# A change to a kernel

A Trainium2 kernel in Tile for eight cores. Each change is traced through the code before it is run; then its result is given, and at the end why.

## The inputs

From the reference program:

~~~python
kernel_name = 'mk_metaformer_d1_conv_nchw384_0df0a3'
~~~

The reference program's inputs, by name, type and shape, before any split over the cores:

~~~text
x: bfloat16 [8, 384, 32, 32]
L0_conv_qkv_w: bfloat16 [384, 1152]
L0_conv_qkv_b: bfloat16 [1152]
L0_conv_proj_w: bfloat16 [384, 384]
L0_conv_proj_b: bfloat16 [384]
L0_conv_mlp_w1: bfloat16 [2, 192]
L0_conv_mlp_b1: bfloat16 [192]
L0_conv_mlp_w2: bfloat16 [192, 8]
L0_conv_mlp_b2: bfloat16 [8]
L0_ffn_W1: bfloat16 [1536, 384]
L0_ffn_b1: bfloat16 [1536]
L0_ffn_W2: bfloat16 [384, 1536]
L0_ffn_b2: bfloat16 [384]
~~~

## The kernel

This version passes the check below. Lines that stand in the diff are not repeated here, as marked.

~~~python
# ... lines 1 to 18 stand in the diff
    qkv_w, qkv_b = ins["L0_conv_qkv_w"], ins["L0_conv_qkv_b"]
    proj_w, proj_b = ins["L0_conv_proj_w"], ins["L0_conv_proj_b"]
    mw1, mb1, mw2 = ins["L0_conv_mlp_w1"], ins["L0_conv_mlp_b1"], ins["L0_conv_mlp_w2"]
# ... lines 22 to 123 stand in the diff
        nc.vector.tensor_copy(gr4[:], gr[:].unsqueeze(1).broadcast_to([1, 4, 32]))
        tp2 = psM.tile([128, 512], F, name="tp2", tag="mi")
        nc.tensor.matmul(tp2[:, 0:1], lhsT=fl(gr4[:]), rhs=onesf[0:1, 0:1], start=True, stop=True)
# ... lines 127 to 288 stand in the diff
            else:
# ... lines 290 to 329 stand in the diff
~~~

## The check

Each version is built for the chip and then run in the instruction-level simulator with its race detector on. The run must end, and the outputs must be finite and agree with the reference within bounds. A version can fail by a data race, a semaphore race, a deadlock, NaN or inf, wrong values, a read of memory that it has not written, or a refusal by the build. The simulator fills memory that was never written with NaN and refuses most reads of bytes that still belong to an earlier tile. Tile gives a tile its slot at its first write; tiles of one tag take their slots in the order in which the code first writes them, while other ready work may be reordered; a deadlock over slots is found when the kernel is built.

## Change 1, to the kernel above

~~~diff
--- before.py
+++ after.py
@@ -1,18 +1,25 @@
 from contextlib import ExitStack
+import ml_dtypes
 import numpy as np
 import concourse.bass as bass
 from concourse import mybir
-from concourse.masks import make_identity
+from concourse.libnrt import PhysicalAddress, get_dma_mask_from_physical, logical_to_physical_core_id
 F = mybir.dt.float32
 B = mybir.dt.bfloat16
 ACT = mybir.ActivationFunctionType
 ALU = mybir.AluOpType
 AX = mybir.AxisListType
+ET = mybir.EngineType
 LIM = 127.99999
+SC = 48.0 ** -0.5
 def input_shard_spec():
     return {"x": (("core_a", "core_b", "hbm"), None, None, None)}
 def fl(ap):
     return ap.rearrange("p a b -> p (a b)")
+def _consts():
+    u, cc = np.meshgrid(31.0 - np.arange(63), 31.0 - np.arange(64), indexing="ij")
+    rel = np.stack([u.reshape(-1), cc.reshape(-1)]).astype(ml_dtypes.bfloat16)
+    return rel
 def kernel(tc, ins, outs):
     nc = tc.nc
     x = ins["x"]
@@ -22,102 +29,152 @@
     W1, b1, W2, b2 = ins["L0_ffn_W1"], ins["L0_ffn_b1"], ins["L0_ffn_W2"], ins["L0_ffn_b2"]
     egrid = nc.dram_tensor("egrid", [8, 4032], B)
     pidm = nc.inline_tensor(np.array([[1.0]] * 5 + [[0.0]] * 3, dtype=np.float32), "ffnmask")
+    reld = nc.inline_tensor(_consts(), "reltab")
+    idd = nc.inline_tensor(np.eye(128, dtype=np.float32), "ident")
     pid = nc.sync.partition_id()
     with tc.sbuf_pool(name="c", bufs=1) as c, tc.sbuf_pool(name="w", bufs=2) as w, \
-            tc.psum_pool(name="s", bufs=2) as psS, tc.psum_pool(name="pv", bufs=1) as psV, \
+            tc.psum_pool(name="s", bufs=2) as psS, tc.psum_pool(name="pv", bufs=2) as psV, \
             tc.psum_pool(name="mi", bufs=2) as psM, ExitStack() as st:
         early = st.enter_context(ExitStack())
         ep = early.enter_context(tc.sbuf_pool(name="early", bufs=1))
+        rel = ep.tile([2, 4032], B, name="rel")
+        nc.sync.dma_start(out=rel[:], in_=reld[:, :])
+        w1s = c.tile([2, 192], B, name="w1s")
+        nc.scalar.dma_start(out=w1s[:], in_=mw1[:, :])
+        mbb = c.tile([128, 2], B, name="mbb")
+        nc.scalar.dma_start(out=mbb[:, 0:1], in_=mb1[0:128].unsqueeze(1))
+        for e in range(2):
+            nc.scalar.dma_start(out=mbb[64 * e:64 * e + 64, 1:2], in_=mb1[128:192].unsqueeze(1))
         xt = c.tile([128, 3, 1024], B, name="xt")
-        nc.sync.dma_start(out=xt[:], in_=x[0].rearrange("(k p) h w -> p k (h w)", p=128))
-        w1s = c.tile([33, 192], B, name="w1s")
-        nc.vector.memset(w1s[:], 0.0)
-        nc.scalar.dma_start(out=w1s[0:1], in_=mw1[0:1, :])
-        nc.scalar.dma_start(out=w1s[32:33], in_=mw1[1:2, :])
-        mb1b = c.tile([96, 2], B, name="mb1b")
-        nc.scalar.dma_start(out=mb1b[:], in_=mb1[:].rearrange("(k p) -> p k", p=96))
-        mb1f = c.tile([96, 2], F, name="mb1f")
-        nc.vector.tensor_copy(mb1f[:], mb1b[:])
-        w2b = c.tile([96, 2, 8], B, name="w2b")
-        nc.scalar.dma_start(out=w2b[:], in_=mw2[:, :].rearrange("(k p) h -> p k h", p=96))
-        w2f = c.tile([96, 2, 32], F, name="w2f")
-        nc.vector.memset(w2f[:], 0.0)
-        nc.vector.tensor_copy(w2f[:, :, 0:8], w2b[:])
-        wqk = c.tile([128, 3, 2, 8, 64], B, name="wqk")
-        nc.gpsimd.memset(wqk[:], 0.0)
-        for k in range(3):
-            for t in range(2):
-                nc.sync.dma_start(
-                    out=wqk[:, k, t, :, 0:48],
-                    in_=qkv_w[k * 128:(k + 1) * 128, t * 384:(t + 1) * 384].rearrange("p (h d) -> p h d", d=48))
-        wv = c.tile([128, 3, 384], B, name="wv")
-        nc.sync.dma_start(out=wv[:], in_=qkv_w[:, 768:1152].rearrange("(k p) n -> p k n", p=128))
+        xv = x[0].rearrange("(k p) h w -> p k (h w)", p=128)
+        for n in range(2):
+            nc.sync.dma_start(out=xt[:, :, n * 512:(n + 1) * 512], in_=xv[:, :, n * 512:(n + 1) * 512])
+        idf = c.tile([128, 128], F, name="idf")
+        nc.scalar.dma_start(out=idf[:], in_=idd[:, :])
+        wraw = c.tile([128, 3, 1152], B, name="wraw")
+        wqv = qkv_w[:, :].rearrange("(k p) n -> p k n", p=128)
+        nc.sync.dma_start(out=wraw[:], in_=wqv)
+        w2b = c.tile([128, 3, 8], B, name="w2b")
+        nc.vector.memset(w2b[:], 0.0)
+        nc.scalar.dma_start(out=w2b[:, 0], in_=mw2[0:128, :])
+        nc.scalar.dma_start(out=w2b[0:64, 1], in_=mw2[128:192, :])
+        nc.scalar.dma_start(out=w2b[64:128, 2], in_=mw2[128:192, :])
         bqb = c.tile([128, 4], B, name="bqb")
         nc.vector.memset(bqb[:], 0.0)
         for hh in range(2):
             nc.scalar.dma_start(
                 out=bqb[hh * 64:hh * 64 + 48, :],
                 in_=qkv_b[0:384].rearrange("(j e d) -> e d j", e=2, d=48)[hh])
+        bv = c.tile([1, 384], B, name="bv")
+        nc.scalar.dma_start(out=bv[:], in_=qkv_b[768:1152].unsqueeze(0))
+        small = c.tile([128, 18], B, name="small")
+        nc.scalar.dma_start(out=small[:, 0:3], in_=proj_b[:].rearrange("(k p) -> p k", p=128))
+        nc.scalar.dma_start(out=small[:, 3:6], in_=b2[:].rearrange("(k p) -> p k", p=128))
+        nc.scalar.dma_start(out=small[:, 6:18], in_=b1[:].rearrange("(k p) -> p k", p=128))
+        msk = c.tile([128, 1], F, name="msk")
+        nc.sync.dma_start(out=msk[:], in_=pidm[bass.ds(pid, 1), :].broadcast_to([128, 1]))
+        w1t = c.tile([128, 3, 1536], B, name="w1t")
+        nc.sync.dma_start_transpose(out=w1t[:], in_=W1[:, :])
+        w2t = c.tile([128, 12, 384], B, name="w2t")
+        nc.sync.dma_start_transpose(out=w2t[:], in_=W2[:, :])
+        ones = c.tile([128, 128], B, name="ones")
+        nc.vector.memset(ones[:], 1.0)
+        onesf = c.tile([1, 128], F, name="onesf")
+        nc.vector.memset(onesf[:], 1.0)
+        mbf = c.tile([128, 2], F, name="mbf")
+        nc.vector.tensor_copy(mbf[:], mbb[:])
+        hidA = ep.tile([128, 4, 1008], F, name="hidA")
+        hidB = ep.tile([128, 2, 1008], F, name="hidB")
+        for n in range(4):
+            ps = psS.tile([128, 2, 512], F, name="ps", tag="s")
+            for m in range(2):
+                nc.tensor.matmul(ps[:, m, 0:504], lhsT=w1s[:, 0:128],
+                                 rhs=rel[:, n * 1008 + m * 504:n * 1008 + m * 504 + 504], start=True, stop=True)
+            nc.scalar.activation(hidA[:, n].rearrange("p (m f) -> p m f", m=2),
+                                 ps[:, :, 0:504], ACT.Gelu, bias=mbf[:, 0:1], scale=1.0 / 31.0)
+        for n in range(2):
+            ps = psS.tile([128, 2, 512], F, name="ps", tag="s")
+            for m in range(2):
+                for e in range(2):
+                    o = (2 * e + n) * 1008 + m * 504
+                    nc.tensor.matmul(ps[64 * e:64 * e + 64, m, 0:504], lhsT=w1s[:, 128:192],
+                                     rhs=rel[:, o:o + 504], start=True, stop=True, skip_group_check=True)
+            nc.scalar.activation(hidB[:, n].rearrange("p (m f) -> p m f", m=2),
+                                 ps[:, :, 0:504], ACT.Gelu, bias=mbf[:, 1:2], scale=1.0 / 31.0)
+        w2f = c.tile([128, 3, 32], F, name="w2f")
+        nc.vector.memset(w2f[:], 0.0)
+        nc.vector.tensor_copy(w2f[:, :, 0:8], w2b[:])
+        gp = [psV.tile([128, 512], F, name=f"gp{m}", tag="pv") for m in range(2)]
+        for m in range(2):
+            for kc in range(2):
+                for q in range(4):
+                    hid = hidA[:, q] if kc == 0 else hidB[:, q % 2]
+                    nc.tensor.matmul(gp[m][32 * q:32 * q + 32, 0:504], lhsT=w2f[:, 0 if kc == 0 else 1 + q // 2],
+                                     rhs=hid[:, m * 504:m * 504 + 504],
+                                     start=(kc == 0), stop=(kc == 1), skip_group_check=True)
+        nc.scalar.preload_act_table_set("natural_log_exp_and_others")
+        def ln_stats(src, n, eps, sq, tag):
+            sl = slice(n * 512, (n + 1) * 512)
+            mps = psM.tile([128, 512], F, name="mps", tag="mi")
+            vps = psM.tile([128, 512], F, name="vps", tag="mi")
+            for k in range(3):
+                nc.tensor.matmul(mps[:], lhsT=ones[:], rhs=src[:, k, sl], start=(k == 0), stop=(k == 2))
+            for k in range(3):
+                nc.tensor.matmul(vps[:], lhsT=ones[:], rhs=sq[:, k], start=(k == 0), stop=(k == 2))
+            mean = w.tile([128, 512], F, name="mean", tag="mean")
+            nc.vector.tensor_scalar(mean[:], mps[:], 1.0 / 384.0, None, op0=ALU.mult)
+            m2 = w.tile([128, 512], F, name="m2", tag="m2")
+            nc.vector.tensor_tensor(m2[:], mean[:], mean[:], op=ALU.mult)
+            var = w.tile([128, 512], F, name="var", tag="var")
+            nc.vector.scalar_tensor_tensor(var[:], in0=vps[:], scalar=1.0 / 384.0, in1=m2[:],
+                                           op0=ALU.mult, op1=ALU.subtract)
+            nc.vector.tensor_scalar(var[:], var[:], 0.0, eps, op0=ALU.max, op1=ALU.add)
+            nc.scalar.activation(var[:], var[:], ACT.Ln)
+            rs = w.tile([128, 512], B, name="rs", tag="rs")
+            nc.scalar.activation(rs[:], var[:], ACT.Exp, scale=-0.5)
+            return mean, rs
+        def ln_apply(src, dst, n, mean, rs):
+            sl = slice(n * 512, (n + 1) * 512)
+            d = w.tile([128, 3, 512], B, name="d", tag="d")
+            nc.vector.tensor_tensor(d[:], src[:, :, sl], mean[:].unsqueeze(1).broadcast_to([128, 3, 512]), op=ALU.subtract)
+            nc.vector.tensor_tensor(dst[:, :, sl], d[:], rs[:].unsqueeze(1).broadcast_to([128, 3, 512]), op=ALU.mult)
+        xn = c.tile([128, 3, 1024], B, name="xn", tag="xn")
+        sts = []
+        for n in range(2):
+            sq = w.tile([128, 3, 512], B, name="sq", tag="sq")
+            sl = slice(n * 512, (n + 1) * 512)
+            (nc.vector if n == 0 else nc.gpsimd).tensor_tensor(sq[:], xt[:, :, sl], xt[:, :, sl], op=ALU.mult)
+            sts.append(ln_stats(xt, n, 1e-6, sq, str(n)))
+        for n in range(2):
+            ln_apply(xt, xn, n, *sts[n])
+        wqk = [c.tile([128, 3, 2, 2, 64], B, name=f"wqk{j}") for j in range(4)]
+        for j in range(4):
+            nc.gpsimd.memset(wqk[j][:], 0.0)
+            for t in range(2):
+                nc.gpsimd.tensor_copy(wqk[j][:, :, t, :, 0:48],
+                                      wraw[:, :, t * 384 + j * 96:t * 384 + j * 96 + 96].rearrange("p k (e d) -> p k e d", e=2))
         bqf = c.tile([128, 4], F, name="bqf")
         nc.vector.tensor_copy(bqf[:], bqb[:])
-        bv = c.tile([1, 384], B, name="bv")
-        nc.scalar.dma_start(out=bv[:], in_=qkv_b[768:1152].unsqueeze(0))
+        smf = c.tile([128, 18], F, name="smf")
+        nc.vector.tensor_copy(smf[:], small[:])
+        pbf, b2f, b1f = smf[:, 0:3], smf[:, 3:6], smf[:, 6:18]
+        idb = c.tile([128, 128], B, name="idb")
+        nc.vector.tensor_copy(idb[:], idf[:])
+        sel = c.tile([128, 2], B, name="sel")
+        nc.vector.tensor_copy(sel[:, 0:1], idf[:, 48:49])
+        nc.vector.tensor_copy(sel[:, 1:2], idf[:, 112:113])
         wp = c.tile([128, 4, 384], B, name="wp")
         nc.gpsimd.memset(wp[:], 0.0)
         for hh in range(2):
             nc.sync.dma_start(
                 out=wp[hh * 64:hh * 64 + 48],
                 in_=proj_w[:, :].rearrange("(j e d) n -> e d j n", e=2, d=48)[hh])
-        small = c.tile([128, 18], B, name="small")
-        nc.scalar.dma_start(out=small[:, 0:3], in_=proj_b[:].rearrange("(k p) -> p k", p=128))
-        nc.scalar.dma_start(out=small[:, 3:6], in_=b2[:].rearrange("(k p) -> p k", p=128))
-        nc.scalar.dma_start(out=small[:, 6:18], in_=b1[:].rearrange("(k p) -> p k", p=128))
-        smf = c.tile([128, 18], F, name="smf")
-        nc.vector.tensor_copy(smf[:], small[:])
-        pbf, b2f, b1f = smf[:, 0:3], smf[:, 3:6], smf[:, 6:18]
-        w1t = c.tile([128, 3, 1536], B, name="w1t")
-        nc.sync.dma_start_transpose(out=w1t[:], in_=W1[:, :])
-        w2t = c.tile([128, 12, 384], B, name="w2t")
-        nc.sync.dma_start_transpose(out=w2t[:], in_=W2[:, :])
-        msk = c.tile([128, 1], F, name="msk")
-        nc.sync.dma_start(out=msk[:], in_=pidm[bass.ds(pid, 1), :].broadcast_to([128, 1]))
-        ones = c.tile([128, 128], B, name="ones")
-        nc.vector.memset(ones[:], 1.0)
-        onesf = c.tile([128, 128], F, name="onesf")
-        nc.vector.memset(onesf[:], 1.0)
-        idf = c.tile([128, 128], F, name="idf")
-        make_identity(nc, idf[:])
-        idb = c.tile([128, 128], B, name="idb")
-        nc.vector.tensor_copy(idb[:], idf[:])
-        sel = c.tile([128, 2], B, name="sel")
-        nc.vector.tensor_copy(sel[:, 0:1], idf[:, 48:49])
-        nc.vector.tensor_copy(sel[:, 1:2], idf[:, 112:113])
-        rel = ep.tile([33, 4032], B, name="rel")
-        nc.gpsimd.memset(rel[:], 0.0)
-        nc.gpsimd.iota(rel[0:1].rearrange("p (u c) -> p u c", c=64), pattern=[[-1, 63], [0, 64]], base=31,
-                       channel_multiplier=0, allow_small_or_imprecise_dtypes=True)
-        nc.gpsimd.iota(rel[32:33].rearrange("p (u c) -> p u c", c=64), pattern=[[0, 63], [-1, 64]], base=31,
-                       channel_multiplier=0, allow_small_or_imprecise_dtypes=True)
-        hid = ep.tile([96, 2, 4032], F, name="hid")
-        for kc in range(2):
-            for n in range(4):
-                ps = psS.tile([128, 2, 512], F, name="ps", tag="s")
-                for m in range(2):
-                    nc.tensor.matmul(ps[0:96, m, 0:504], lhsT=w1s[:, kc * 96:(kc + 1) * 96],
-                                     rhs=rel[:, n * 1008 + m * 504:n * 1008 + m * 504 + 504], start=True, stop=True)
-                nc.scalar.activation(hid[:, kc, n * 1008:(n + 1) * 1008].rearrange("p (m f) -> p m f", m=2),
-                                     ps[0:96, :, 0:504], ACT.Gelu, bias=mb1f[:, kc:kc + 1], scale=1.0 / 31.0)
-        gp = psV.tile([128, 2, 512], F, name="gp", tag="pv")
+        gm = c.tile([128, 2], F, name="gm")
         for m in range(2):
-            for kc in range(2):
-                for q in range(4):
-                    nc.tensor.matmul(gp[32 * q:32 * q + 32, m, 0:504], lhsT=w2f[:, kc],
-                                     rhs=hid[:, kc, q * 1008 + m * 504:q * 1008 + m * 504 + 504],
-                                     start=(kc == 0), stop=(kc == 1), skip_group_check=True)
-        gm = c.tile([128, 1], F, name="gm")
-        nc.vector.tensor_reduce(gm[:], gp[:, :, 0:504], AX.XY, ALU.max)
+            nc.vector.tensor_reduce(gm[:, m:m + 1], gp[m][:, 0:504], AX.X, ALU.max)
+        nc.vector.tensor_tensor(gm[:, 0:1], gm[:, 0:1], gm[:, 1:2], op=ALU.max)
         tp = psM.tile([128, 512], F, name="tp", tag="mi")
-        nc.tensor.transpose(tp[0:1, 0:128], gm[:], idf[:])
+        nc.tensor.transpose(tp[0:1, 0:128], gm[:, 0:1], idf[:])
         gr = c.tile([1, 32], F, name="gr")
         nc.vector.tensor_reduce(gr[:], tp[0:1, 0:128].rearrange("p (q h) -> p h q", q=4), AX.X, ALU.max)
         gr4 = c.tile([1, 4, 32], F, name="gr4")
@@ -127,162 +184,204 @@
         nbias = c.tile([128, 1], F, name="nbias")
         nc.vector.tensor_scalar(nbias[:], tp2[:, 0:1], -1.0, 66.0, op0=ALU.mult, op1=ALU.add)
         eg = c.tile([128, 2, 504], B, name="eg")
-        nc.scalar.activation(eg[:], gp[:, :, 0:504], ACT.Exp, bias=nbias[:, 0:1])
+        for m in range(2):
+            nc.scalar.activation(eg[:, m], gp[m][:, 0:504], ACT.Exp, bias=nbias[:, 0:1])
         for q in range(4):
-            nc.scalar.dma_start(out=egrid[:, q * 1008:(q + 1) * 1008], in_=fl(eg[32 * q:32 * q + 8]))
+            nc.sync.dma_start(out=egrid[:, q * 1008:(q + 1) * 1008], in_=fl(eg[32 * q:32 * q + 8]))
         early.close()
         att = st.enter_context(ExitStack())
-        esp = att.enter_context(tc.sbuf_pool(name="es", bufs=14, reuse_waits="tile"))
-        ptp = att.enter_context(tc.sbuf_pool(name="pt", bufs=6, reuse_waits="tile"))
+        ptp = att.enter_context(tc.sbuf_pool(name="pt", bufs=20, reuse_waits="tile"))
         ea = att.enter_context(tc.sbuf_pool(name="ea", bufs=1, reuse_waits="tile"))
-        E = [ea.tile([128, 60, 32], B, name=f"E{h}") for h in range(8)]
+        E = [ea.tile([128, 2, 60, 32], B, name=f"E{j}") for j in range(4)]
         for h in range(8):
             for a in range(4):
-                nc.sync.dma_start(out=E[h][32 * a:32 * a + 32],
+                nc.sync.dma_start(out=E[h // 2][32 * a:32 * a + 32, h % 2],
                                   in_=bass.AP(tensor=egrid, offset=h * 4032 + a * 64, ap=[[1, 32], [64, 60], [1, 32]]))
-        def layernorm(src, dst, eps):
-            sq = c.tile([128, 3, 1024], B, name="sq", tag="sq")
+        qT = [ea.tile([128, 1024], B, name=f"qT{j}") for j in range(4)]
+        kT = [ea.tile([128, 1024], B, name=f"kT{j}") for j in range(4)]
+        vs = [ea.tile([128, 8, 2, 64], B, name=f"vs{j}") for j in range(4)]
+        for j in range(4):
+            nc.gpsimd.memset(vs[j][:], 1.0)
+        def rev(n):
+            hi = 1023 - n * 512
+            lo = hi - 512
+            return slice(hi, lo if lo >= 0 else None, -1)
+        def q_proj(j, n):
+            ps = psM.tile([128, 512], F, name="psq", tag="mi")
             for k in range(3):
-                nc.gpsimd.tensor_tensor(sq[:, k], src[:, k], src[:, k], op=ALU.mult)
-            mps = psS.tile([128, 2, 512], F, name="mps", tag="s")
-            vps = psS.tile([128, 2, 512], F, name="vps", tag="s")
-            for n in range(2):
+                nc.tensor.matmul(ps[:], lhsT=fl(wqk[j][:, k, 0]), rhs=xn[:, k, n * 512:(n + 1) * 512],
+                                 start=(k == 0), stop=(k == 2))
+            nc.vector.tensor_scalar(qT[j][:, rev(n)], ps[:], bqf[:, j:j + 1], None, op0=ALU.add)
+        def k_proj(j, n):
+            ps = psM.tile([128, 512], F, name="psk", tag="mi")
+            for k in range(3):
+                nc.tensor.matmul(ps[:], lhsT=fl(wqk[j][:, k, 1]), rhs=xn[:, k, n * 512:(n + 1) * 512],
+                                 start=(k == 0), stop=(k == 2))
+            nc.vector.tensor_copy(kT[j][:, n * 512:(n + 1) * 512], ps[:])
+        def v_proj(j, n):
+            ps = psM.tile([128, 512], F, name="psv", tag="mi")
+            for i in range(4):
+                kt = 4 * n + i
+                o = ps[:, i * 96:(i + 1) * 96]
                 for k in range(3):
-                    nc.tensor.matmul(mps[:, n], lhsT=ones[:], rhs=src[:, k, n * 512:(n + 1) * 512],
-                                     start=(k == 0), stop=(k == 2))
-                for k in range(3):
-                    nc.tensor.matmul(vps[:, n], lhsT=ones[:], rhs=sq[:, k, n * 512:(n + 1) * 512],
-                                     start=(k == 0), stop=(k == 2))
-            mean = c.tile([128, 1024], F, name="mean", tag="mean")
-            nc.vector.tensor_scalar(mean[:], fl(mps[:]), 1.0 / 384.0, None, op0=ALU.mult)
-            m2 = c.tile([128, 1024], F, name="m2", tag="ln")
-            nc.vector.tensor_tensor(m2[:], mean[:], mean[:], op=ALU.mult)
-            var = c.tile([128, 1024], F, name="var", tag="var")
-            nc.vector.scalar_tensor_tensor(var[:], in0=fl(vps[:]), scalar=1.0 / 384.0, in1=m2[:],
-                                           op0=ALU.mult, op1=ALU.subtract)
-            epst = c.tile([128, 1], F, name="epst", tag="epst")
-            nc.vector.memset(epst[:], eps)
-            nc.vector.tensor_scalar(var[:], var[:], 0.0, None, op0=ALU.max)
-            ln = c.tile([128, 1024], F, name="ln", tag="ln")
-            nc.scalar.activation(ln[:], var[:], ACT.Ln, bias=epst[:, 0:1])
-            rs = c.tile([128, 1024], B, name="rs", tag="rs")
-            nc.scalar.activation(rs[:], ln[:], ACT.Exp, scale=-0.5)
+                    nc.tensor.matmul(o, lhsT=xn[:, k, kt * 128:(kt + 1) * 128], rhs=wraw[:, k, 768 + j * 96:864 + j * 96],
+                                     start=(k == 0), stop=False)
+                nc.tensor.matmul(o, lhsT=ones[0:1, :], rhs=bv[:, j * 96:(j + 1) * 96], start=False, stop=True)
+            nc.vector.tensor_copy(vs[j][:, 4 * n:4 * n + 4, :, 0:48],
+                                  ps[:, 0:384].rearrange("p (t e d) -> p t e d", t=4, e=2))
+        oT = [c.tile([128, 1024], B, name=f"oT{j}") for j in range(4)]
+        ous = {}
+        def norm_a(j, n, pv):
+            ou = w.tile([128, 512], B, name="ou", tag="ou")
+            nc.vector.tensor_copy(ou[:], pv[:])
+            ous[j, n] = ou
+        def norm_b(j, n):
+            ou = ous[j, n]
+            lp = psM.tile([128, 512], F, name="lp", tag="mi")
+            for q in range(4):
+                nc.tensor.matmul(lp[:, 2 * q:2 * q + 2], lhsT=ou[:, q * 128:(q + 1) * 128], rhs=sel[:],
+                                 start=True, stop=True, skip_group_check=True)
+            lr = w.tile([128, 8], F, name="lr", tag="lr")
+            nc.vector.reciprocal(lr[:], lp[:, 0:8])
+            lb = w.tile([128, 4, 2, 64], B, name="lb", tag="lb")
+            nc.vector.tensor_copy(lb[:], lr[:].rearrange("p (q e) -> p q e", e=2).unsqueeze(3).broadcast_to([128, 4, 2, 64]))
+            ous[j, n] = (ou, lb)
+        def norm_c(j, n):
+            ou, lb = ous.pop((j, n))
+            rb = psM.tile([128, 512], F, name="rb", tag="mi")
+            for q in range(4):
+                nc.tensor.matmul(rb[:, q * 128:(q + 1) * 128], lhsT=fl(lb[:, q]), rhs=idb[:],
+                                 start=True, stop=True, skip_group_check=True)
+            nc.vector.tensor_tensor(oT[j][:, rev(n)], rb[:], ou[:], op=ALU.mult)
+        def bin_mean1(g, nm1):
+            ps = psM.tile([128, 512], F, name="psb", tag="mi")
             for k in range(3):
-                d = w.tile([128, 1024], B, name="d")
-                nc.vector.tensor_tensor(d[:], src[:, k], mean[:], op=ALU.subtract)
-                nc.vector.tensor_tensor(dst[:, k], d[:], rs[:], op=ALU.mult)
-        xn = c.tile([128, 3, 1024], B, name="xn")
-        layernorm(xt, xn, 1e-6)
-        qT = c.tile([128, 4, 1024], B, name="qT")
-        kT = c.tile([128, 4, 1024], B, name="kT")
-        vs = c.tile([128, 8, 8, 64], B, name="vs")
-        nc.gpsimd.memset(vs[:], 1.0)
-        def qk_proj(j):
-            for t, dst in ((0, qT), (1, kT)):
-                for n in range(2):
-                    ps = psM.tile([128, 512], F, name="psq", tag="mi")
-                    for k in range(3):
-                        nc.tensor.matmul(ps[:], lhsT=wqk[:, k, t, 2 * j:2 * j + 2].rearrange("p e d -> p (e d)"),
-                                         rhs=xn[:, k, n * 512:(n + 1) * 512], start=(k == 0), stop=(k == 2))
-                    if t == 0:
-                        hi = 1023 - n * 512
-                        lo = hi - 512
-                        o = dst[:, j, hi:(lo if lo >= 0 else None):-1]
-                        nc.vector.tensor_scalar(o, ps[:], bqf[:, j:j + 1], None, op0=ALU.add)
-                    else:
-                        nc.vector.tensor_copy(dst[:, j, n * 512:(n + 1) * 512], ps[:])
-        qk_proj(0)
-        for kt in range(8):
-            ps = psM.tile([128, 512], F, name="psv", tag="mi")
-            for k in range(3):
-                nc.tensor.matmul(ps[:, 0:384], lhsT=xn[:, k, kt * 128:(kt + 1) * 128], rhs=wv[:, k],
-                                 start=(k == 0), stop=False)
-            nc.tensor.matmul(ps[:, 0:384], lhsT=ones[0:1, :], rhs=bv[:], start=False, stop=True)
-            nc.vector.tensor_copy(vs[:, kt, :, 0:48], ps[:, 0:384].rearrange("p (h d) -> p h d", d=48))
-        oT = c.tile([128, 4, 1024], B, name="oT")
-        SC = 48.0 ** -0.5
-        for j in range(4):
-            if j < 3:
-                qk_proj(j + 1)
-            pv = psV.tile([128, 2, 512], F, name="pv", tag="pv")
-            for kt in range(8):
+                nc.tensor.matmul(ps[:, 0:307], lhsT=ones[:], rhs=w1t[:, k, g * 307:(g + 1) * 307], start=(k == 0), stop=(k == 2))
+            nc.vector.tensor_reduce(nm1[:, g:g + 1], ps[:, 0:307], AX.X, ALU.add)
+        def bin_mean2(nm2):
+            ps = psM.tile([128, 512], F, name="psb", tag="mi")
+            for k in range(12):
+                nc.tensor.matmul(ps[:, 0:380], lhsT=ones[:], rhs=w2t[:, k, 0:380], start=(k == 0), stop=(k == 11))
+            nc.vector.tensor_reduce(nm2[:, 0:5], ps[:, 0:380].rearrange("p (g f) -> p g f", g=5), AX.X, ALU.add)
+        def bin_scale(nm, cnt):
+            nc.vector.tensor_scalar(nm[:], nm[:], 1.0 / cnt, None, op0=ALU.mult)
+        def bin_apply(wt, g, gs, nm):
+            v = wt[:, :, g * gs:(g + 1) * gs]
+            nc.vector.tensor_scalar(v, v, nm[:, g:g + 1], 1e30, op0=ALU.subtract, op1=ALU.mult)
+            nc.vector.tensor_scalar(v, v, 1.0, -1.0, op0=ALU.min, op1=ALU.max)
+        nm1 = c.tile([128, 5], F, name="nm1")
+        nm2 = c.tile([128, 5], F, name="nm2")
+        t = c.tile([128, 3, 1024], B, name="t")
+        tn = c.tile([128, 3, 1024], B, name="tn", tag="xn")
+        def proj(n, m):
+            ps = psM.tile([128, 512], F, name="psp", tag="mi")
+            sl = slice(n * 512, (n + 1) * 512)
+            for j in range(4):
+                nc.tensor.matmul(ps[:], lhsT=wp[:, j, m * 128:(m + 1) * 128], rhs=oT[j][:, sl],
+                                 start=(j == 0), stop=(j == 3))
+            nc.vector.scalar_tensor_tensor(t[:, m, sl], in0=ps[:], scalar=pbf[:, m:m + 1], in1=xt[:, m, sl],
+                                           op0=ALU.add, op1=ALU.add)
+        l2 = {}
+        def ln2_sq(n):
+            sq = w.tile([128, 3, 512], B, name="sq", tag="sq")
+            sl = slice(n * 512, (n + 1) * 512)
+            nc.vector.tensor_tensor(sq[:], t[:, :, sl], t[:, :, sl], op=ALU.mult)
+            l2[n] = sq
+        def ln2_stats(n):
+            l2[n] = ln_stats(t, n, 1e-5, l2[n], "t")
+        def ln2_apply(n):
+            ln_apply(t, tn, n, *l2[n])
+        units = [(j, n, kt) for j in range(4) for n in range(2) for kt in range(8)]
+        N = len(units)
+        fill = {}
+        def at(step, f, *a):
+            fill.setdefault(step, []).append((f, a))
+        for j in range(1, 4):
+            b0 = 16 * (j - 1)
+            for i, (f, n) in enumerate(((q_proj, 0), (k_proj, 0), (k_proj, 1), (q_proj, 1), (v_proj, 0), (v_proj, 1))):
+                at(b0 + (5 if j == 1 else 3) + 2 * i, f, j, n)
+        for g in range(5):
+            at(17 + 2 * g, bin_mean1, g, nm1)
+        at(27, bin_scale, nm1, 307.0 * 384.0)
+        at(28, bin_mean2, nm2)
+        at(29, bin_scale, nm2, 76.0 * 1536.0)
+        for g in range(5):
+            at(34 + 2 * g, bin_apply, w1t, g, 307, nm1)
+            at(35 + 2 * g, bin_apply, w2t, g, 76, nm2)
+        with tc.manual_schedule(engines={ET.PE, ET.Activation, ET.DVE, ET.Pool}):
+            nc.vector.memset(w1t[:, :, 1535:1536], 0.0)
+            nc.vector.memset(w2t[:, :, 380:384], 0.0)
+            k_proj(0, 0)
+            q_proj(0, 0)
+            k_proj(0, 1)
+            q_proj(0, 1)
+            v_proj(0, 0)
+            v_proj(0, 1)
+            stile, ptile, pvt = {}, {}, {}
+            def qk(i):
+                j, n, kt = units[i]
+                s = psS.tile([128, 2, 512], F, name="s", tag="s")
+                qo = 512 * (1 - n)
                 for hh in range(2):
-                    h = 2 * j + hh
-                    r = slice(hh * 64, hh * 64 + 64)
-                    s = psS.tile([128, 2, 512], F, name="s", tag="s")
-                    for n in range(2):
-                        nc.tensor.matmul(s[:, n], lhsT=kT[r, j, kt * 128:(kt + 1) * 128],
-                                         rhs=qT[r, j, n * 512:(n + 1) * 512], start=True, stop=True)
-                    e = esp.tile([128, 1024], B, name="e")
-                    nc.scalar.activation(e[:], fl(s[:]), ACT.Exp, scale=SC)
-                    p = ptp.tile([128, 1024], B, name="p")
-                    eng = nc.gpsimd if (kt == 3) else nc.vector
-                    eng.tensor_tensor(p[:], e[:], fl(E[h][:, 4 * kt:4 * kt + 32]), op=ALU.mult)
-                    for n in range(2):
-                        nc.tensor.matmul(pv[r, n], lhsT=vs[:, kt, h], rhs=p[:, n * 512:(n + 1) * 512],
-                                         start=(kt == 0), stop=(kt == 7), skip_group_check=True)
-            ou = w.tile([128, 1024], B, name="ou")
-            nc.vector.tensor_copy(ou[:], fl(pv[:]))
-            lp = psM.tile([128, 512], F, name="lp", tag="mi")
-            for qt in range(8):
-                nc.tensor.matmul(lp[:, 2 * qt:2 * qt + 2], lhsT=ou[:, qt * 128:(qt + 1) * 128], rhs=sel[:],
-                                 start=True, stop=True, skip_group_check=True)
-            lr = w.tile([128, 16], F, name="lr")
-            nc.vector.reciprocal(lr[:], lp[:, 0:16])
-            lb = w.tile([128, 8, 2, 64], B, name="lb")
-            nc.vector.tensor_copy(lb[:], lr[:].rearrange("p (q e) -> p q e", e=2).unsqueeze(3).broadcast_to([128, 8, 2, 64]))
-            for n in range(2):
-                rb = psM.tile([128, 512], F, name="rb", tag="mi")
-                for q in range(4):
-                    nc.tensor.matmul(rb[:, q * 128:(q + 1) * 128],
-                                     lhsT=lb[:, 4 * n + q].rearrange("p e d -> p (e d)"), rhs=idb[:],
-                                     start=True, stop=True, skip_group_check=True)
-                hi = 1023 - n * 512
-                lo = hi - 512
-                nc.vector.tensor_tensor(oT[:, j, hi:(lo if lo >= 0 else None):-1], rb[:], ou[:, n * 512:(n + 1) * 512], op=ALU.mult)
+                    r = slice(64 * hh, 64 * hh + 64)
+                    nc.tensor.matmul(s[:, hh], lhsT=kT[j][r, kt * 128:(kt + 1) * 128], rhs=qT[j][r, qo:qo + 512],
+                                     start=True, stop=True)
+                stile[i] = s
+            def soft(i):
+                j, n, kt = units[i]
+                p = ptp.tile([128, 2, 512], B, name="p")
+                nc.scalar.activation(p[:], stile.pop(i)[:], ACT.Exp, scale=SC)
+                ro = 4 * kt + 16 * (1 - n)
+                ew = E[j][:, :, ro:ro + 16].rearrange("p e a b -> p e (a b)")
+                (nc.gpsimd if i % 4 == 1 else nc.vector).tensor_tensor(p[:], p[:], ew, op=ALU.mult)
+                ptile[i] = p
+            def pvm(i):
+                j, n, kt = units[i]
+                if kt == 0:
+                    pvt[j, n] = psV.tile([128, 512], F, name="pv", tag="pv")
+                pv = pvt[j, n]
+                p = ptile.pop(i)
+                for hh in range(2):
+                    nc.tensor.matmul(pv[64 * hh:64 * hh + 64, :], lhsT=vs[j][:, kt, hh], rhs=p[:, hh],
+                                     start=(kt == 0), stop=(kt == 7), skip_group_check=True)
+            LAG = 6
+            qk(0)
+            for i in range(N + LAG + 8):
+                if i + 1 < N:
+                    qk(i + 1)
+                if i < N:
+                    soft(i)
+                if LAG <= i < N + LAG:
+                    pvm(i - LAG)
+                    j, n, kt = units[i - LAG]
+                    if kt == 7:
+                        norm_a(j, n, pvt.pop((j, n)))
+                        at(i + 1, norm_b, j, n)
+                        at(i + 2, norm_c, j, n)
+                        if j == 3:
+                            for m in range(3):
+                                at(i + 3 + m, proj, n, m)
+                            at(i + 5, ln2_sq, n)
+                            at(i + 6, ln2_stats, n)
+                            at(i + 7, ln2_apply, n)
+                for f, a in fill.pop(i, []):
+                    f(*a)
+            for i in sorted(fill):
+                for f, a in fill[i]:
+                    f(*a)
         att.close()
         lt = st.enter_context(tc.sbuf_pool(name="late", bufs=1, reuse_waits="tile"))
-        def binarize(wt, nk, gs, ncol, tag):
-            wb = wt
-            sums = c.tile([128, 8], F, name="sums" + tag)
-            for g in range(5):
-                nc.vector.tensor_reduce(sums[:, g:g + 1], wt[:, :, g * gs:(g + 1) * gs], AX.XY, ALU.add)
-            mp = psM.tile([128, 512], F, name="mp", tag="mi")
-            nc.tensor.matmul(mp[:, 0:5], lhsT=onesf[:], rhs=sums[:, 0:5], start=True, stop=True)
-            mean = c.tile([128, 8], F, name="wm" + tag)
-            nc.vector.tensor_scalar(mean[:, 0:5], mp[:, 0:5], 1.0 / (gs * nk * 128), None, op0=ALU.mult)
-            nc.gpsimd.memset(wb[:, :, 5 * gs:ncol], 0.0)
-            for g in range(5):
-                sl = slice(g * gs, (g + 1) * gs)
-                nc.gpsimd.tensor_scalar(wb[:, :, sl], wt[:, :, sl], mean[:, g:g + 1], 1e30, op0=ALU.subtract, op1=ALU.mult)
-                nc.gpsimd.tensor_scalar(wb[:, :, sl], wb[:, :, sl], 1.0, -1.0, op0=ALU.min, op1=ALU.max)
-            return wb
-        w1b = binarize(w1t, 3, 307, 1536, "1")
-        w2bn = binarize(w2t, 12, 76, 384, "2")
-        t = c.tile([128, 3, 1024], B, name="t")
-        for n in range(2):
-            for m in range(3):
-                ps = psM.tile([128, 512], F, name="psp", tag="mi")
-                for j in range(4):
-                    nc.tensor.matmul(ps[:], lhsT=wp[:, j, m * 128:(m + 1) * 128], rhs=oT[:, j, n * 512:(n + 1) * 512],
-                                     start=(j == 0), stop=(j == 3))
-                sl = slice(n * 512, (n + 1) * 512)
-                nc.vector.scalar_tensor_tensor(t[:, m, sl], in0=ps[:], scalar=pbf[:, m:m + 1], in1=xt[:, m, sl],
-                                               op0=ALU.add, op1=ALU.add)
-        tn = c.tile([128, 3, 1024], B, name="tn", tag="xn")
-        layernorm(t, tn, 1e-5)
-        def gscale(mx, nm, mult, tag):
+        def gscale(mx, mult, tag):
             mx1 = c.tile([128, 1], F, name="mx1" + tag)
-            nc.vector.tensor_reduce(mx1[:], mx[:, 0:nm], AX.X, ALU.max)
+            nc.vector.tensor_reduce(mx1[:], mx[:], AX.X, ALU.max)
             tp = psM.tile([128, 512], F, name="tpg", tag="mi")
             nc.tensor.transpose(tp[0:1, 0:128], mx1[:], idf[:])
             g = c.tile([1, 4], F, name="g" + tag)
             nc.vector.tensor_reduce(g[:, 0:1], tp[0:1, 0:128], AX.X, ALU.max)
-            nc.vector.tensor_scalar(g[:, 1:2], g[:, 0:1], 1e-5, None, op0=ALU.add)
+            nc.vector.tensor_scalar(g[:, 1:2], g[:, 0:1], 1e-5, 1.0 / 128.0, op0=ALU.add, op1=ALU.mult)
             nc.vector.reciprocal(g[:, 2:3], g[:, 1:2])
-            nc.vector.tensor_scalar(g[:, 3:4], g[:, 2:3], 128.0, None, op0=ALU.mult)
             gb = psM.tile([128, 512], F, name="gb", tag="mi")
-            nc.tensor.matmul(gb[:, 0:1], lhsT=onesf[0:1, :], rhs=g[:, 3:4], start=True, stop=True)
+            nc.tensor.matmul(gb[:, 0:1], lhsT=onesf[0:1, :], rhs=g[:, 2:3], start=True, stop=True)
             s = c.tile([128, 1], F, name="s" + tag)
             if mult is None:
                 nc.vector.tensor_copy(s[:], gb[:, 0:1])
@@ -290,40 +389,59 @@
                 nc.vector.tensor_tensor(s[:], gb[:, 0:1], mult[:], op=ALU.mult)
             return s
         y = lt.tile([128, 12, 1024], B, name="y")
-        mx = c.tile([128, 12], F, name="mx")
-        for m in range(12):
-            ps = psS.tile([128, 2, 512], F, name="psf", tag="s")
-            for n in range(2):
+        mx = c.tile([128, 24], F, name="mx")
+        for n in range(2):
+            sl = slice(n * 512, (n + 1) * 512)
+            for m in range(12):
+                pool, tag = ((psS, "s"), (psV, "pv"), (psM, "mi"))[m % 3]
+                ps = pool.tile([128, 512], F, name="psf", tag=tag)
                 for k in range(3):
-                    nc.tensor.matmul(ps[:, n], lhsT=w1b[:, k, m * 128:(m + 1) * 128], rhs=tn[:, k, n * 512:(n + 1) * 512],
+                    nc.tensor.matmul(ps[:], lhsT=w1t[:, k, m * 128:(m + 1) * 128], rhs=tn[:, k, sl],
                                      start=(k == 0), stop=(k == 2))
-            nc.scalar.activation(y[:, m], fl(ps[:]), ACT.Identity, bias=b1f[:, m:m + 1])
-            nc.vector.tensor_reduce(mx[:, m:m + 1], y[:, m], AX.X, ALU.max, apply_absolute_value=True)
-        s1 = gscale(mx, 12, None, "1")
-        acc = [psS.tile([128, 2, 512], F, name="acc0", tag="s"), psS.tile([128, 2, 512], F, name="acc1", tag="s"),
-               psV.tile([128, 2, 512], F, name="acc2", tag="pv")]
+                nc.scalar.activation(y[:, m, sl], ps[:], ACT.Identity, bias=b1f[:, m:m + 1])
+                nc.vector.tensor_reduce(mx[:, 12 * n + m:12 * n + m + 1], y[:, m, sl], AX.X, ALU.max, apply_absolute_value=True)
+        s1 = gscale(mx, None, "1")
+        acc = [psS.tile([128, 2, 512], F, name="acc0", tag="s"), psS.tile([128, 2, 512], F, name="acc1", tag="s")]
+        av = [psV.tile([128, 512], F, name="av0", tag="pv"), psV.tile([128, 512], F, name="av1", tag="pv")]
+        def accs(o, n):
+            return acc[o][:, n] if o < 2 else av[n][:]
         for m in range(12):
             nc.scalar.activation(y[:, m], y[:, m], ACT.Gelu, scale=s1[:, 0:1])
             nc.vector.tensor_scalar(y[:, m], y[:, m], LIM, None, op0=ALU.min)
             for o in range(3):
                 for n in range(2):
-                    nc.tensor.matmul(acc[o][:, n], lhsT=w2bn[:, m, o * 128:(o + 1) * 128], rhs=y[:, m, n * 512:(n + 1) * 512],
+                    nc.tensor.matmul(accs(o, n), lhsT=w2t[:, m, o * 128:(o + 1) * 128], rhs=y[:, m, n * 512:(n + 1) * 512],
                                      start=(m == 0), stop=(m == 11))
         z = lt.tile([128, 3, 1024], F, name="z")
-        mz = c.tile([128, 3], F, name="mz")
+        mz = c.tile([128, 6], F, name="mz")
         for o in range(3):
-            nc.scalar.activation(z[:, o], fl(acc[o][:]), ACT.Identity, bias=b2f[:, o:o + 1])
-            nc.vector.tensor_reduce(mz[:, o:o + 1], z[:, o], AX.X, ALU.max, apply_absolute_value=True)
-        s2 = gscale(mz, 3, msk, "2")
-        ob = c.tile([128, 3, 1024], B, name="ob", tag="sq")
+            for n in range(2):
+                sl = slice(n * 512, (n + 1) * 512)
+                nc.scalar.activation(z[:, o, sl], accs(o, n), ACT.Identity, bias=b2f[:, o:o + 1])
+                nc.vector.tensor_reduce(mz[:, 2 * o + n:2 * o + n + 1], z[:, o, sl], AX.X, ALU.max, apply_absolute_value=True)
+        s2 = gscale(mz, msk, "2")
+        ob = [c.tile([128, 1024], B, name=f"ob{o}") for o in range(3)]
         for o in range(3):
             nc.vector.tensor_scalar(z[:, o], z[:, o], s2[:, 0:1], LIM, op0=ALU.mult, op1=ALU.min)
-            nc.vector.scalar_tensor_tensor(ob[:, o], in0=z[:, o], scalar=-LIM, in1=t[:, o], op0=ALU.max, op1=ALU.add)
-        every = lt.tile([128, 8, 3072], B, name="every")
-        with tc.collective(replica_groups=[list(range(8))], shared_outs=[every[:]], sems=1) as cc:
-            (recv,) = cc.sems
-            cc.remote_dma_broadcast_einops(every[:], fl(ob[:]), remote_sem=recv, repeat="R p f -> S p R f")
-            cc.wait_inc(recv, 16, acquire=[every[:]])
-        for r in range(8):
-            nc.sync.dma_start(out=outs[0][r].rearrange("(k p) h w -> p k (h w)", p=128),
-                              in_=every[:, r].rearrange("p (k f) -> p k f", k=3))
+            nc.vector.scalar_tensor_tensor(ob[o][:], in0=z[:, o], scalar=-LIM, in1=t[:, o], op0=ALU.max, op1=ALU.add)
+        ev = [lt.tile([128, 8, 1024], B, name=f"ev{o}") for o in range(3)]
+        with tc.collective(replica_groups=[list(range(8))], shared_outs=[e[:] for e in ev], sems=3) as cc:
+            for arm in tc.SwitchCoreId([ET.Pool], n=512):
+                r = arm.logical % 8
+                dst = logical_to_physical_core_id(arm.logical - r, arm.node_id_4, trn_type="TRN2")
+                pa = PhysicalAddress.from_phys(dst)
+                mask = get_dma_mask_from_physical(arm.pa.phys, dst)
+                total = 0
+                for q in range(8):
+                    pq = logical_to_physical_core_id(arm.logical - r + q, arm.node_id_4, trn_type="TRN2")
+                    total += bin(get_dma_mask_from_physical(pq, dst)).count("1")
+                for o in range(3):
+                    cc.remote_dma(ev[o][:, r], ob[o][:], remote_sem=cc.sems[o], pid=pa.pnc, routing_id=pa.rid,
+                                  dma_engine_mask=mask)
+                if r == 0:
+                    for o in range(3):
+                        cc.wait_inc(cc.sems[o], total, acquire=[ev[o][:]])
+        for o in range(3):
+            for r in range(0, 8, 4):
+                nc.sync.dma_start(out=outs[0][r:r + 4, o * 128:(o + 1) * 128].rearrange("r p h w -> p r (h w)"),
+                                  in_=ev[o][:, r:r + 4])
~~~

### Trace

1. Hunks in order.
   - Constants: `rel` and `idf` now load from inline tensors instead of iota and `make_identity`.
   - `psV` goes to bufs=2 with one-bank tiles.
   - The bias MLP hidden layer splits into `hidA`/`hidB`, with a 128-row `w2f`.
   - Layernorm becomes `ln_stats`/`ln_apply` per 512-column half.
   - `wqk`, `qT`, `kT`, `vs`, `oT` and `E` split per head pair j.
   - `eg` is written per m.
   - Attention runs over `units` (j, n, kt) inside `tc.manual_schedule` with LAG 6 and a `fill` table.
   - Weight binarization runs in place, and `proj` and the second layernorm enter the fill.
   - The FFN tiles rotate over three PSUM tags.
   - The broadcast becomes per-core `remote_dma`, with a wait only for `r == 0`.

2. PSUM. `psS` holds `[128, 2, 512]` F, 2 banks × 2 slots = 4. `psV` is 1 × 2 = 2 and `psM` is 1 × 2 = 2. The sum is 8 banks, and the Trainium skill (PSUM) gives 8 banks of 2 KiB per partition. The `acc` pair takes both `s` slots and the `av` pair both `pv` slots, while `gscale` uses `mi`. It fits.

3. SBUF at the attention peak.
   - `ptp`: 20 × 2048 = 40960.
   - `ea`: E 4 × 7680, qT 8192, kT 8192, vs 8192 = 55296.
   - `w`: about 15.4 KB × 2 = 30.8 KB.
   - `c`: about 74 KB (xt, wraw, w1t, w2t, xn, wqk, wp, oT, t, ob and small tiles).
   - The total is near 201,000 bytes, against about 208 KiB = 212,992. The margin is over 10 KB, so space is not the problem.

4. Bias MLP. Element o of `hidA` covers quarter q at n = q. `hidB` puts quarter 2e+n on partitions 64e.. at index n, from `o = (2 * e + n) * 1008 + m * 504`. The reader uses `hidB[:, q % 2]` with `w2f[:, 1 + q // 2]`. For q=3 this is n=1, e=1, whose weight slice 2 is filled on rows 64:128 and zero elsewhere because of `nc.vector.memset(w2b[:], 0.0)`. The indices agree. All rows of `hidB` are written, since both e halves of the PSUM tile are filled.

5. Slots in the manual schedule. `s(i+1)` needs the slot of `s(i-1)`, released by `soft(i-1)`, which is earlier on Activation. `p` lives from `soft(i)` to `pvm` at i+6, about 7 of 20 slots. `pv` is released by `norm_a` right after its last kt. `ln_stats` takes both `mi` slots, and DVE reads both next. No cycle appears. `tn` shares tag `xn` with bufs=1. The last xn read is `v_proj(3, 1)` at step 32+3+10 = 45, long before the first `ln2_apply`, so that wait can be met.

6. Fill timing. For j=3, n=0, kt=7 the unit index is 48+7 = 55, reached as `i - LAG` at i = 61. Then `norm_b` goes at 62, `norm_c` at 63 and `proj(0, m)` at 64, 65, 66. For n=1 the unit is 63, reached at i = 69, so `norm_c(3, 1)` comes at 71. The loop ends at 64+6+8 = 78, past 76, so `ln2_apply(1)` runs. All four compute engines are in the manual schedule, so code order applies to them.

7. Which columns does `qT` hold? `q_proj(j, n)` writes `qT[j][:, rev(n)]`. `rev(0)` is slice(1023, 511, -1), columns 1023 down to 512; `rev(1)` is slice(511, None, -1), columns 511 down to 0. Token t therefore sits at column 1023 - t. In `qk`, `qo = 512 * (1 - n)`, so n=0 reads columns 512..1023, and column c of the score is token 511 - c. `ro = 4 * kt + 16 * (1 - n)` picks the matching 16 rows of E. Unit n is thus token block n, and q and E agree.

8. Does the output go back to the right tokens? `norm_c` writes `oT[j][:, rev(n)]` from `ou`, whose column c for n=0 is token 511 - c. `rev(0)` sends c to column 1023 - c, so token t lands at column t + 512. For n=1, token 1023 - c lands at 511 - c. The removed code took `ou` by position block: position p = n·512 + c went to 1023 - p. There n named the position half; here it names the token half, so the halves of `oT` are swapped. The token mapping needs columns 511 - c for n=0.

9. What does `proj` read? `sl = slice(n * 512, (n + 1) * 512)` and `rhs=oT[j][:, sl]` for j = 0..3. At i = 64, `proj(0, 0)` reads `oT[3][:, 0:512]`. The writers of `oT[3]` are `norm_c(3, 0)` at 63, columns 512..1023, and `norm_c(3, 1)` at 71, columns 0..511. The read at 64 therefore precedes the only writer of its bytes. `oT` has no memset, and `oT3` is a distinct name in the bufs=1 pool `c`, so no earlier write exists. For j = 0..2 both halves are written by then, but swapped.

10. Is this dependent on the schedule? The write at 71 is later in code than the read, so it becomes a write after read and nothing can pull it forward. The later write even waits for the read. The unwritten bytes are NaN.

11. Remaining places. `bin_apply` runs at 34–43 on the whole of both weights after the means at 27 and 29; the order is consistent. The FFN loop reads `tn` by half, after both applies. In the collective, each core sends to slot `r` of the base core and only `r == 0` waits. Other cores then read an `ev` nobody filled locally; how the builder and the check treat those cores does not show in the printed lines, and it lies after step 9 anyway.

12. Ranking. The certain fault met first is step 9: `proj(0, m)` multiplies a half of `oT[3]` that no instruction has written. The swapped halves of step 8 would give wrong values even if the bytes held data. The expected failure is a read of never-written memory; a report as NaN is the nearest alternative, since that memory is filled with NaN.

Verdict before the run: it reads memory that it has not written, or goes out of bounds (chance of passing: 3 in 100).

### Result

The version read memory that it had not written, or went out of bounds.

~~~text
concourse.bass_interp.WorkerFailure: Worker process crashed during simulation: 1 (exit code 1), 2 (exit code 1), 3 (exit code 1), 4 (exit code 1), 5 (exit code 1), 6 (exit code 1), 7 (exit code 1), 8 (exit code 1)
Worker 1 raised RuntimeError: Attempt to read data for sbuf tensor oT3_367 (id: 71) accessed memory that's uninitialized
(The other workers' errors are in this exception's `raised`, and on stderr.)
~~~

## Trying a fix

Steps 8 and 9 found this fault. The message's `oT3_367` is `oT[3]`, whose columns 0:512 `proj(0, 0)` reads at i = 64, before `norm_c(3, 1)` fills them at 71. The repair must send token block n to half n: `rev(1 - n)` in `norm_c`.

~~~diff
--- before.py
+++ after.py
@@ -253,5 +253,5 @@
                 nc.tensor.matmul(rb[:, q * 128:(q + 1) * 128], lhsT=fl(lb[:, q]), rhs=idb[:],
                                  start=True, stop=True, skip_group_check=True)
-            nc.vector.tensor_tensor(oT[j][:, rev(n)], rb[:], ou[:], op=ALU.mult)
+            nc.vector.tensor_tensor(oT[j][:, rev(1 - n)], rb[:], ou[:], op=ALU.mult)
         def bin_mean1(g, nm1):
             ps = psM.tile([128, 512], F, name="psb", tag="mi")
~~~

For n = 0 the write goes to columns 511 down to 0, at step 63, before `proj(0, 0)` at 64; column c lands at 511 - c, its own token. For n = 1 the upper half is filled at 71, before step 72. The patch adds no space. The remaining risk is the collective: cores with `r` other than 0 receive nothing into `ev` and still copy it to `outs`, which the first failure would have hidden. Chance of passing: 66 in 100.

The patched version read memory that it had not written, or went out of bounds.

~~~text
concourse.bass_interp.WorkerFailure: Worker process crashed during simulation: 2 (exit code 1), 4 (exit code 1), 5 (exit code 1), 6 (exit code 1), 7 (exit code 1), 8 (exit code 1)
Worker 2 raised RuntimeError: Attempt to read data for sbuf tensor ev0_1698 (id: 189) accessed memory that's potentially conflicting with
- E0_312 (line 195, id: 52)
- p_1252 (line 332, id: 155)
- p_1262 (line 332, id: 157)
~~~

### A second try, on top of the first

The first fault is gone: `oT3` no longer appears, and a second one it hid shows. Worker 2 reads `ev0_1698`, whose bytes still belong to `E0_312`, `p_1252` and `p_1262` of the closed attention pools. `dst` is computed from `arm.logical - r`, so every core sends only to its group's base core, and only the arm `r == 0` announces a count. The final loop still runs everywhere, and a core with another `r` copies an `ev` that nothing wrote. The change replaced the broadcast with these sends. A repair must fill `ev` on each core that reads it. Skipping the copies elsewhere would leave those cores' `outs` empty, so each of the three chunks is broadcast instead, keeping `ev[o]`, `ob[o]` and one semaphore per chunk. Each receiver gains 2 from each of 8 senders, 16 per semaphore.

~~~diff
--- before.py
+++ after.py
@@ -427,19 +427,8 @@
         ev = [lt.tile([128, 8, 1024], B, name=f"ev{o}") for o in range(3)]
         with tc.collective(replica_groups=[list(range(8))], shared_outs=[e[:] for e in ev], sems=3) as cc:
-            for arm in tc.SwitchCoreId([ET.Pool], n=512):
-                r = arm.logical % 8
-                dst = logical_to_physical_core_id(arm.logical - r, arm.node_id_4, trn_type="TRN2")
-                pa = PhysicalAddress.from_phys(dst)
-                mask = get_dma_mask_from_physical(arm.pa.phys, dst)
-                total = 0
-                for q in range(8):
-                    pq = logical_to_physical_core_id(arm.logical - r + q, arm.node_id_4, trn_type="TRN2")
-                    total += bin(get_dma_mask_from_physical(pq, dst)).count("1")
-                for o in range(3):
-                    cc.remote_dma(ev[o][:, r], ob[o][:], remote_sem=cc.sems[o], pid=pa.pnc, routing_id=pa.rid,
-                                  dma_engine_mask=mask)
-                if r == 0:
-                    for o in range(3):
-                        cc.wait_inc(cc.sems[o], total, acquire=[ev[o][:]])
+            for o in range(3):
+                cc.remote_dma_broadcast_einops(ev[o][:], ob[o][:], remote_sem=cc.sems[o], repeat="R p f -> S p R f")
+            for o in range(3):
+                cc.wait_inc(cc.sems[o], 16, acquire=[ev[o][:]])
         for o in range(3):
             for r in range(0, 8, 4):
~~~

Every core now receives all eight slices of each `ev[o]`, and each output copy waits for 16 on that chunk's own semaphore. The call has the form that passed before the change, with 1024 columns in place of 3072. The three `ev` tiles take the 48 KiB that `every` took, so space is unchanged. Three broadcasts in one collective are new, and values past this point have not yet been compared; both are moderate risks. Chance of passing: 82 in 100.

The patched version passed the check.

The run confirms both edits together: the half swap in `norm_c` and the broadcast, whose count of 16 per semaphore holds. Neither was passed alone, and no chip ran the patched version. It cures both faults but gives up the change's sends to one base core. The second try's claim that skipping copies "would leave those cores' `outs` empty" holds, but no run showed that the check needs them filled.

## Why change 1 failed

The rule comes from code and message together: a tile range must be written before a matmul or a DMA copy reads it. Before the change, `ou` held position blocks, so reversing block n filled the right half, and every write of `oT` stood before the projection loop.

The second fault has the same rule across cores. A core may read a receive buffer only if a send, or a write of its own, fills that core's own copy; a count announced in one arm, padded at the join, supplies no data. Before the change the broadcast wrote `every` on all eight cores. By the code seven cores receive no send, while the message lists six workers; the printed lines do not show why the seventh is missing.

A chip would be harmed by both. The matmul would take whatever bytes lay in `oT[3]`, and for j = 0..2 the halves are swapped in any case. The cores without a send into `ev` would store leftover bytes to their `outs`. The code settles this.

The trace in hindsight. Steps 8 and 9 decided the first failure, and the runs bear out both.

Three slips, all harmless. Step 1 lists `E` among the tiles that split, but its eight per-head tiles were joined into four pair tiles. Step 11 says `bin_apply` runs "on the whole of both weights". It covers 5 × 307 = 1535 of 1536 columns and 5 × 76 = 380 of 384; memsets zero the rest. Steps 1 and 11 also say that only `r == 0` waits. `cc.wait_inc` there only announces a count, and the copies after the join wait for the largest count on every core, since the join pads the other arms up to it. What those cores lack is the data, not a wait.

Step 11 also left a doubt about cores other than `r == 0`, and set it aside as coming after step 9. The first try's run turned that doubt into the second fault. The patched version lacks it, since the broadcast fills `ev` on every core before the stores.

To carry over. When a loop's block index changes meaning from position half to token half in a reversed layout, recompute the destination slice with numbers. Then check that the first consumer's columns are written before its step in the schedule. When a broadcast becomes sends to one core, check also what each other core still reads.
